# A change to a kernel

A Trainium2 kernel in Tile. Each change is traced through the code before it is run; then its result is given, and at the end why.

## The inputs

The reference program's inputs, by name, type and shape:

~~~text
x: float32 [64, 32, 256]
ctx_1024: float32 [64, 257, 256]
L0_xattn_Wq: float32 [256, 256]
L0_xattn_bq: float32 [256]
L0_xattn_Wk: float32 [256, 256]
L0_xattn_bk: float32 [256]
L0_xattn_Wv: float32 [256, 256]
L0_xattn_bv: float32 [256]
L0_xattn_Wo: float32 [256, 256]
L0_xattn_bo: float32 [256]
L0_attn_Wqkv: float32 [256, 768]
L0_attn_bqkv: float32 [768]
L0_attn_Wout: float32 [256, 256]
L0_attn_bout: float32 [256]
L0_attn_Wgate: float32 [256, 256]
L0_attn_bgate: float32 [256]
L0_attn_pos_bias: float32 [40, 16]
L0_ffn_w_gate: float32 [768, 256]
L0_ffn_w_up: float32 [768, 256]
L0_ffn_w_down: float32 [256, 768]
L1_xattn_Wq: float32 [256, 256]
L1_xattn_bq: float32 [256]
L1_xattn_Wk: float32 [256, 256]
L1_xattn_bk: float32 [256]
L1_xattn_Wv: float32 [256, 256]
L1_xattn_bv: float32 [256]
L1_xattn_Wo: float32 [256, 256]
L1_xattn_bo: float32 [256]
L1_attn_Wqkv: float32 [256, 768]
L1_attn_bqkv: float32 [768]
L1_attn_W1p: float32 [256, 64]
L1_attn_W2p: float32 [256, 64]
L1_attn_plucker_scale: float32 [16]
L1_attn_Wout: float32 [256, 256]
L1_attn_bout: float32 [256]
L1_ffn_w1_w: float32 [1024, 256]
L1_ffn_w1_s: float32 [1024]
L1_ffn_w2_w: float32 [1024, 256]
L1_ffn_w2_s: float32 [1024]
L1_ffn_h1_w: float32 [1024, 1024]
L1_ffn_h1_s: float32 [1024]
L1_ffn_h2_w: float32 [1024, 1024]
L1_ffn_h2_s: float32 [1024]
L1_ffn_w3_w: float32 [256, 1024]
L1_ffn_w3_s: float32 [256]
~~~

## The kernel

This version passes the check below. Parts that the changes do not touch are left out, as marked.

~~~python
from contextlib import ExitStack
import numpy as np
import concourse.bass as bass
import concourse.tile as tile
from concourse import bass_isa, mybir
from concourse._compat import with_exitstack
from concourse.masks import make_identity
F32 = mybir.dt.float32
F32R = mybir.dt.float32r
I32 = mybir.dt.int32
I16 = mybir.dt.int16
AF = mybir.ActivationFunctionType
ALU = mybir.AluOpType
AX = mybir.AxisListType
PSUM = bass.MemoryType.PSUM
B, L, D, S = 64, 32, 256, 257
H, HD = 16, 16
NT = B * L
P = 128
NTILE = NT // P
NST = NTILE // 4
ST = 4 * P
SK = S - 1
F0 = 768
F1 = 1024
NEG = -1.0e30
MAGIC = 12582912.0
QMAX = 32767.0
EPS = 1e-5
_COLS = {}
_n = 0
for _name, _w in (
    ("x0_bq", 2), ("x0_bk", 2), ("a0_bq", 2), ("a0_bk", 2), ("a0_bg", 2),
    ("x1_bq", 2), ("x1_bk", 2), ("a1_bq", 2), ("a1_bk", 2), ("plk", 1),
    ("w1_s", 8), ("w2_s", 8), ("h1_s", 8), ("h2_s", 8),
# ... lines 36 to 38 left out
NCOL = _n
_ROWS = {n: i for i, n in enumerate(
    ("x0_bv", "x0_bo", "a0_bv", "a0_bo", "x1_bv", "x1_bo", "a1_bv", "a1_bo", "w3_s"))}
NROW = len(_ROWS)
F1_W = (("f1_w1", 2, F1), ("f1_w2", 2, F1), ("f1_h1", 8, F1), ("f1_h2", 8, F1), ("f1_w3", 8, D))
M_H8, M_H16, M_CAUSAL, M_BATCH, M_J = 0, 8, 24, 56, 60
NMASK = M_J + 96
def bc(ap, axis, n):
    a = ap.unsqueeze(axis)
    shape = list(a.shape)
    shape[axis] = n
    return a.to_broadcast(shape)
@with_exitstack
def tile_perceiver(ctx: ExitStack, tc: tile.TileContext, d: dict, out: bass.AP):
    nc = tc.nc
    const = ctx.enter_context(tc.tile_pool(name="const", bufs=1))
    small = ctx.enter_context(tc.tile_pool(name="small", bufs=3))
    ps = {}
    def psum_plan(stack, **bufs):
        ps.clear()
        for tag, n in bufs.items():
            ps[tag] = stack.enter_context(
                tc.tile_pool(name=f"ps_{tag}", bufs=n, space=PSUM, reuse_waits="tile")
            )
    def bank(tag):
        tag = tag if tag in ps else "mm"
        return ps[tag].tile([P, 512], F32, tag=tag, name=tag)
    def mm_bank(i):
        return bank("mm") if i % 2 == 0 or "sc" not in ps else bank("sc")
    x = const.tile([P, NTILE, D], F32, tag="x", name="x")
    x_view = d["x"].rearrange("(t p) e -> p t e", p=P)
    for st in range(NST):
        nc.sync.dma_start(x[:, 4 * st : 4 * st + 4, :], x_view[:, 4 * st : 4 * st + 4, :])
    cols = const.tile([P, NCOL], F32, tag="cols", name="cols")
    nc.scalar.dma_start(cols, d["cols"])
    masks = const.tile([P, NMASK], F32, tag="masks", name="masks")
    nc.scalar.dma_start(masks, d["masks"])
    w3_s = const.tile([P, D], F32, tag="w3_s", name="w3_s")
# ... lines 77 to 80 left out
    rowp = upto_f1.enter_context(tc.tile_pool(name="rowp", bufs=1))
    rows = rowp.tile([P, NROW, D], F32, tag="rows", name="rows")
# ... lines 83 to 86 left out
    posb = posp.enter_context(tc.tile_pool(name="posp", bufs=1, side="right")).tile([P, H, L], F32, tag="posb", name="posb")
    nc.scalar.dma_start(posb.rearrange("p h s -> p (h s)"), d["posb"])
    ident = const.tile([P, P], F32, tag="ident", name="ident")
    make_identity(nc, ident)
    eps = const.tile([P, 1], F32, tag="eps", name="eps")
    nc.gpsimd.memset(eps, EPS)
    def col(name, i=0):
        a = _COLS[name][0] + i
        return cols[:, a : a + 1]
    def row(name):
        return rows[:, _ROWS[name], :]
    h8 = masks[:, M_H8 : M_H8 + 8]
# ... lines 99 to 102 left out
    posb2 = rowp.tile([P, 2, 2, 2, 4, L], F32, tag="posb2", name="posb2")
    posr = posb.rearrange("p (m r h) s -> p m r h s", m=2, r=2)
    for i2 in range(2):
        for m in range(2):
            for r in range(2):
                nc.vector.tensor_tensor(posb2[:, r, i2, m], posr[:, m, r], bc(causal, 1, 4), ALU.add)
    posb2 = posb2.rearrange("p r i m h s -> p (r i m h) s")
    posp.close()
    mask0 = bc(causal, 1, 32)
    h4 = const.tile([P, 4], F32, tag="h4", name="h4")
    nc.vector.tensor_tensor(h4, h8[:, 0:4], h8[:, 4:8], ALU.add)
    bias_of_head = {}
    for _b in ("x0_bk", "a0_bk", "a1_bk"):
        bh = const.tile([P, 2, 4], F32, tag=f"bh_{_b}", name=f"bh_{_b}")
        c0 = _COLS[_b][0]
        nc.vector.tensor_tensor(bh, bc(cols[:, c0 : c0 + 2], 2, 4), bc(h4, 1, 2), ALU.mult)
        bias_of_head[_b] = bh
    half_bg = const.tile([P, 2], F32, tag="half_bg", name="half_bg")
    a = _COLS["a0_bg"][0]
    nc.vector.tensor_scalar(half_bg, cols[:, a : a + 2], 0.5, None, ALU.mult)
    def load_w(pool, name, n, kt=2):
        w = pool.tile([P, kt, n], F32, tag=name, name=name)
        nc.sync.dma_start(w, d[name].rearrange("(k p) n -> p k n", p=P))
        return w
    def ln_stats(t0, n, tag):
        st6 = small.tile([P, n, 6], F32, tag=f"st6{tag}", name="st6", bufs=1)
        mv = small.tile([P, n, 2], F32, tag=f"mv{tag}", name="mv", bufs=2)
        for i in range(n):
            nc.vector.bn_stats(st6[:, i, :], x[:, t0 + i, :])
            nc.vector.bn_aggr(mv[:, i, :], st6[:, i, :])
        std = small.tile([P, n], F32, tag=f"std{tag}", name="std", bufs=1)
        nc.scalar.activation(std, mv[:, :, 1], AF.Sqrt, bias=eps)
        rstd = small.tile([P, n], F32, tag=f"rstd{tag}", name="rstd", bufs=2)
        nc.vector.reciprocal(rstd, std)
        return mv, rstd
    def ln_transposed(pool, t0, stats, i0, dst):
        mv, rstd = stats
        xns = []
        for i in range(4):
            xn = pool.tile([P, D], F32, tag="xn", name="xn", bufs=3)
            nc.vector.tensor_scalar(
                xn, x[:, t0 + i, :], mv[:, i0 + i, 0:1], rstd[:, i0 + i : i0 + i + 1],
                ALU.subtract, ALU.mult,
            )
            xns.append(xn)
        for k in range(2):
            pt = bank("tr" if "tr" in ps else "mm")
            for i in range(4):
                nc.tensor.transpose(
                    pt[:, i * P : (i + 1) * P], xns[i][:, k * P : (k + 1) * P], ident
                )
            nc.scalar.copy(dst[:, k, :], pt)
    def proj_T(w, c0, src, i):
        pm = mm_bank(i)
        for k in range(2):
            nc.tensor.matmul(
                pm, lhsT=w[:, k, c0 : c0 + P], rhs=src[:, k, :], start=(k == 0), stop=(k == 1)
            )
        return pm
    def proj_qk(pool, w, c0, src, bias, tag):
        o = pool.tile([P, 2, ST], F32, tag=tag, name=tag, bufs=2)
        for m in range(2):
            pm = proj_T(w, c0 + m * P, src, m)
            nc.scalar.activation(o[:, m, :], pm, AF.Identity, bias=col(bias, m))
        return o
    def proj_k_spread(pool, w, c0, src, bias):
        kb = pool.tile([P, 2, 16, 4, L], F32, tag="kb", name="kb", bufs=2)
        bh = bias_of_head[bias]
        for m in range(2):
            pm = proj_T(w, c0 + m * P, src, 0)
            for h in range(4):
                nc.scalar.activation(
                    kb[:, m, :, h, :],
                    pm.rearrange("p (b l) -> p b l", l=L),
                    AF.Identity,
                    bias=bh[:, m, h : h + 1],
                    scale=h4[:, h : h + 1],
                )
        return kb
    def row2(pool, name):
        r2 = pool.tile([P, 2, D], F32, tag="row2", name="row2", bufs=1)
        nc.gpsimd.tensor_copy(r2, bc(row(name), 1, 2))
        return r2
    def proj_v(w, c0, src, r2, vz):
        for p2 in range(2):
            pm = bank("mm")
            for i2 in range(2):
                i = 2 * p2 + i2
                for k in range(2):
                    nc.tensor.matmul(
                        pm[:, i2 * D : (i2 + 1) * D],
                        lhsT=src[:, k, i * P : (i + 1) * P],
                        rhs=w[:, k, c0 : c0 + D],
                        start=(k == 0), stop=(k == 1),
                    )
            nc.vector.tensor_tensor(
                vz[:, 2 * p2 : 2 * p2 + 2].rearrange("p i q c e -> p (i q) c e")[:, :, 0:3:2, :],
                pm.rearrange("p (q c e) -> p q c e", c=2, e=HD),
                r2.rearrange("p i (q c e) -> p (i q) c e", c=2, e=HD),
                ALU.add,
            )
    def pair_scores(qT, kb, ip, extra=None):
        sc = ps["sc2"].tile([P, 2, 512], F32, tag="sc2", name="sc2")
        for i2 in range(2):
            i = 2 * ip + i2
            c0 = i2 * 256
            if extra is not None:
                lT, jbs = extra
                jb = jbs[i2].rearrange("p b (m r h) s -> p b r m (h s)", m=2, r=2)
                for b in range(4):
                    at = i * P + b * L
                    for r in range(2):
                        nc.tensor.matmul(
                            sc[b * L : (b + 1) * L, r, c0 : c0 + 256],
                            lhsT=lT[:, at : at + L],
                            rhs=jb[:, b, r],
                            start=True, stop=False,
                        )
            for m in range(2):
                for b in range(4):
                    at = i * P + b * L
                    for r in range(2):
                        rs = slice(64 * r, 64 * r + 64)
                        nc.tensor.matmul(
                            sc[b * L : (b + 1) * L, r, c0 + m * P : c0 + (m + 1) * P],
                            lhsT=qT[rs, m, at : at + L],
                            rhs=kb[rs, m, 4 * i + b].rearrange("p h s -> p (h s)"),
                            start=extra is None, stop=extra is None or m == 1,
                        )
        return sc
    def pair_weights(pool, sc, mask):
        sm = pool.tile([P, 32, L], F32, tag="sm", name="sm", bufs=2)
        nc.vector.tensor_tensor(
            sm, sc.rearrange("p r (x s) -> p (r x) s", s=L), mask, ALU.add
        )
        mx = small.tile([P, 32], F32, tag="mx", name="mx")
        nc.vector.tensor_reduce(mx, sm, AX.X, ALU.max)
        nc.vector.tensor_tensor(sm, sm, bc(mx, 2, L), ALU.subtract)
        pe = sm
        nc.scalar.activation(pe, sm, AF.Exp)
        yield
        sums = small.tile([P, 32], F32, tag="sums", name="sums")
        nc.vector.tensor_reduce(sums, pe, AX.X, ALU.add)
        rec = small.tile([P, 32], F32, tag="rec2", name="rec2")
        nc.vector.reciprocal(rec, sums)
        nc.vector.tensor_tensor(pe, pe, bc(rec, 2, L), ALU.mult)
        pt = pool.tile([P, 32, L], F32, tag="pt", name="pt", bufs=1)
        nc.vector.transpose(
            pt.rearrange("p x l -> p (x l)"), pe.rearrange("p x l -> p (x l)")
        )
        pb = pool.tile([P, 32, 4, L], F32, tag="pb", name="pb", bufs=2)
        for b in range(4):
            nc.scalar.activation(pb[:, :, b, :], pt, AF.Copy, scale=bmask[:, b : b + 1])
        return pb
    def pair_out(pool, t, ip, pb, vz, w, gate=None):
        po = bank("o")
        for i2 in range(2):
            for m in range(2):
                for h2 in range(2):
                    for j in range(4):
                        h8 = 2 * j + h2
                        nc.tensor.matmul(
                            po[32 * j : 32 * j + 32, i2 * 256 + m * P : i2 * 256 + (m + 1) * P],
                            lhsT=vz[:, 2 * ip + i2, 4 * m + j, h2 : h2 + 2, :].rearrange(
                                "p c e -> p (c e)"
                            ),
                            rhs=pb[:, (h8 // 4) * 16 + i2 * 8 + m * 4 + h8 % 4].rearrange(
                                "p b l -> p (b l)"
                            ),
                            start=(h2 == 0), stop=(h2 == 1),
                        )
        oT = pool.tile([P, 2, 2, P], F32, tag="oT2", name="oT2", bufs=2)
        if gate is None:
            nc.scalar.copy(oT, po.rearrange("p (i m n) -> p i m n", i=2, m=2))
        else:
            nc.vector.tensor_tensor(
                oT, po.rearrange("p (i m n) -> p i m n", i=2, m=2),
                gate.rearrange("p m (i n) -> p i m n", i=2), ALU.mult,
            )
        yield
        py = bank("o")
        for i2 in range(2):
            for m in range(2):
                nc.tensor.matmul(
                    py[:, i2 * D : (i2 + 1) * D], lhsT=oT[:, i2, m, :], rhs=w[:, m, :],
                    start=(m == 0), stop=(m == 1),
                )
        xs = x[:, t : t + 2, :]
        nc.vector.tensor_tensor(xs, py.rearrange("p (i e) -> p i e", i=2), xs, ALU.add)
    def pair(pool, st, ip, qT, kb, vz, mask, w, gate=None, extra=None):
        sc = pair_scores(qT, kb, ip, extra)
        pb = yield from pair_weights(pool, sc, mask)
        yield from pair_out(pool, 4 * st + 2 * ip, ip, pb, vz, w, gate)
    def pair_pipeline(prelude, pair_, aside=None):
        going = []
        def step():
            for gen in list(going):
                if next(gen, going) is going:
                    going.remove(gen)
        now = prelude(0)
        for st in range(NST):
            for ip in range(2):
                going.append(pair_(st, ip, now))
                step()
                if aside is not None:
                    next(aside, None)
                    next(aside, None)
                if ip == 0 and st + 1 < NST:
                    ahead = prelude(st + 1)
            now = ahead
        while going:
            step()
    def add_row(st, name):
        xs = x[:, 4 * st : 4 * st + 4, :]
        nc.gpsimd.tensor_tensor(xs, xs, bc(row(name), 1, 4), ALU.add)
    def value_tiles(pool):
        vzs = []
        for n in range(2):
            vz = pool.tile([P, 4, 8, 3, HD], F32, tag=f"vz{n}", name=f"vz{n}", bufs=1)
            nc.gpsimd.memset(vz, 0.0)
            vzs.append(vz)
        return vzs
    NF = F0 // P
    upto_x1 = ExitStack()
    w_f0 = upto_x1.enter_context(tc.tile_pool(name="w_f0", bufs=1, side="right"))
    wupT = w_f0.tile([P, 2, F0], F32, tag="wupT", name="wupT")
    wgtT = w_f0.tile([P, 2, F0], F32, tag="wgtT", name="wgtT")
    wdnT = w_f0.tile([P, NF, D], F32, tag="wdnT", name="wdnT")
    def dequantize(pool):
        for name, dst, no, ni in (
            ("f0_gt", wgtT, F0, D), ("f0_up", wupT, F0, D), ("f0_dn", wdnT, D, F0),
        ):
            a = no // P
            w = pool.tile([P, a, ni], F32, tag="w", name="w", bufs=1)
            nc.sync.dma_start(w, d[name].rearrange("(a p) i -> p a i", p=P))
            nb = a * ni // 32
            wb = w.rearrange("p a (n e) -> p (a n) e", e=32)
            yield
            s = pool.tile([P, nb], F32, tag="s", name="s", bufs=1)
            nc.vector.tensor_reduce(s, wb, AX.X, ALU.max, apply_absolute_value=True)
            nc.vector.tensor_scalar(s, s, 1.0 / 7.0, 1e-12, ALU.mult, ALU.max)
            rs = pool.tile([P, nb], F32, tag="rs", name="rs", bufs=1)
            nc.vector.reciprocal(rs, s)
            yield
            nc.vector.tensor_tensor(wb, wb, bc(rs, 2, 32), ALU.mult)
            nc.vector.tensor_scalar(w, w, MAGIC, MAGIC, ALU.add, ALU.subtract)
            yield
            nc.vector.tensor_tensor(wb, wb, bc(s, 2, 32), ALU.mult)
            flat = dst.rearrange("p k n -> p (k n)")
            blocks = [(k, j) for k in range(ni // P) for j in range(a)]
            for n0 in range(0, len(blocks), 4):
                yield
                pt = bank("mm")
                for n, (k, j) in enumerate(blocks[n0 : n0 + 4]):
                    nc.tensor.transpose(
                        pt[:, n * P : (n + 1) * P], w[:, j, k * P : (k + 1) * P], ident
                    )
                nc.scalar.copy(flat[:, n0 * P : (n0 + 4) * P], pt)
    with (
        ExitStack() as psx,
        tc.tile_pool(name="w_l0", bufs=1) as wp,
        tc.tile_pool(name="l0", bufs=1) as pool,
    ):
        psum_plan(psx, mm=2, o=2, sc2=2)
        dequantizing = dequantize(pool)
        x0_wk = load_w(wp, "x0_wk", D)
        c_view = d["ctx32T"].rearrange("(k p) n -> p k n", p=P)
        def load_c(st):
            if st < NST:
                cTs[st] = wp.tile([P, 2, ST], F32, tag="cT", name="cT", bufs=2)
                nc.sync.dma_start(cTs[st], c_view[:, :, st * ST : (st + 1) * ST])
        cTs = {}
        load_c(0)
        x0_wq = load_w(wp, "x0_wq", D)
        x0_wv = load_w(wp, "x0_wv", D)
        x0_wo = load_w(wp, "x0_wo", D)
        load_c(1)
        a0_wqkv = load_w(wp, "a0_wqkv", 3 * D)
        a0_wg = load_w(wp, "a0_wg", D)
        a0_wo = load_w(wp, "a0_wo", D)
        vzs = value_tiles(pool)
        stats = ln_stats(0, NTILE, "all")
        r2 = row2(pool, "x0_bv")
        def prelude_x0(st, r2=r2):
            xT = pool.tile([P, 2, ST], F32, tag="xT", name="xT", bufs=2)
            ln_transposed(pool, 4 * st, stats, 4 * st, xT)
            add_row(st, "x0_bo")
            cs = cTs[st]
            kb = proj_k_spread(pool, x0_wk, 0, cs, "x0_bk")
            qT = proj_qk(pool, x0_wq, 0, xT, "x0_bq", "qT")
            proj_v(x0_wv, 0, cs, r2, vzs[st % 2])
            load_c(st + 2)
            return kb, qT
        def pair_x0(st, ip, pre):
            kb, qT = pre
            return pair(pool, st, ip, qT, kb, vzs[st % 2], mask0, x0_wo)
        pair_pipeline(prelude_x0, pair_x0, dequantizing)
        r2 = row2(pool, "a0_bv")
        def prelude_a0(st, r2=r2):
            xT = pool.tile([P, 2, ST], F32, tag="xT", name="xT", bufs=2)
            ln_transposed(pool, 4 * st, ln_stats(4 * st, 4, "st"), 0, xT)
            add_row(st, "a0_bo")
            kb = proj_k_spread(pool, a0_wqkv, D, xT, "a0_bk")
            qT = proj_qk(pool, a0_wqkv, 0, xT, "a0_bq", "qT")
            gate = pool.tile([P, 2, ST], F32, tag="gate", name="gate", bufs=2)
            for m in range(2):
                pm = proj_T(a0_wg, m * P, xT, m)
                nc.scalar.activation(
                    gate[:, m, :], pm, AF.Tanh, bias=half_bg[:, m : m + 1], scale=0.5
                )
            nc.vector.tensor_scalar(gate, gate, 0.5, 0.5, ALU.mult, ALU.add)
            proj_v(a0_wqkv, 2 * D, xT, r2, vzs[st % 2])
            return kb, qT, gate
        def pair_a0(st, ip, pre):
            kb, qT, gate = pre
            return pair(
                pool, st, ip, qT, kb, vzs[st % 2], posb2, a0_wo,
                gate[:, :, ip * 2 * P : (ip + 1) * 2 * P],
            )
        pair_pipeline(prelude_a0, pair_a0, dequantizing)
        for _ in dequantizing:
            pass
    w_l1 = upto_f1.enter_context(tc.tile_pool(name="w_l1", bufs=1, reuse_waits="tile"))
    x1_wq = load_w(w_l1, "x1_wq", D)
    x1_wk = load_w(w_l1, "x1_wk", D)
    x1_wv = load_w(w_l1, "x1_wv", D)
    x1_wo = load_w(w_l1, "x1_wo", D)
    a1_wqkv = load_w(w_l1, "a1_wqkv", 3 * D)
    a1_wp = load_w(w_l1, "a1_wp", P)
    a1_wo = load_w(w_l1, "a1_wo", D)
    ps4 = ExitStack()
    psum_plan(ps4, pp=3, o=2)
    magic = const.tile([P, 1], F32, tag="magic", name="magic")
    nc.gpsimd.memset(magic, MAGIC)
    def wide():
        return ps["pp"].tile([P, 2, ST], F32, tag="pp", name="pp")
    def low(t):
        return t.bitcast(I16).rearrange("p (n two) -> p n two", two=2)[:, :, 0]
    def absmax(dst, src):
        nc.vector.tensor_reduce(dst, src, AX.X, ALU.max, apply_absolute_value=True)
    with tc.tile_pool(name="f0", bufs=1, reuse_waits="tile") as pool:
        def scale_of(mx, tag, pre=None):
            m1 = small.tile([P, 1], F32, tag="m1", name="m1")
            nc.vector.tensor_reduce(m1, mx, AX.X, ALU.max)
            m2 = small.tile([P, 1], F32, tag="m2", name="m2")
            nc.gpsimd.partition_all_reduce(m2, m1, P, bass_isa.ReduceOp.max)
            s = small.tile([P, 1], F32, tag=f"s{tag}", name="s", bufs=1)
            if pre is not None:
                nc.vector.tensor_tensor(m2, m2, pre, ALU.mult)
            nc.vector.tensor_scalar(s, m2, 1.0 / QMAX, 1e-12, ALU.mult, ALU.max)
            r = small.tile([P, 1], F32, tag=f"r{tag}", name="r", bufs=1)
            nc.vector.reciprocal(r, s)
            if pre is not None:
                nc.vector.tensor_tensor(r, r, pre, ALU.mult)
            return s, r
        xT = pool.tile([P, NST, 2, ST], F32, tag="xT", name="xT")
        mx = small.tile([P, NST], F32, tag="mx_x", name="mx_x", bufs=1)
        for st in range(NST):
            mv, rstd = ln_stats(4 * st, 4, "st")
            xns = []
            for i in range(4):
                xn = pool.tile([P, D], F32, tag="xn", name="xn", bufs=8)
                nc.vector.tensor_scalar(
                    xn, x[:, 4 * st + i, :], mv[:, i, 0:1], rstd[:, i : i + 1],
                    ALU.subtract, ALU.mult,
                )
                xns.append(xn)
            pt = wide()
            for k in range(2):
                for i in range(4):
                    nc.tensor.transpose(
                        pt[:, k, i * P : (i + 1) * P], xns[i][:, k * P : (k + 1) * P], ident
                    )
            nc.scalar.copy(xT[:, st], pt)
            absmax(mx[:, st : st + 1], pt.rearrange("p k n -> p (k n)"))
        sx, rx = scale_of(mx, "x")
        for st in range(NST):
            xs = xT[:, st].rearrange("p k n -> p (k n)")
            nc.vector.tensor_scalar(xs, xs, rx, MAGIC, ALU.mult, ALU.add)
            nc.vector.tensor_scalar(xs, xs, MAGIC, sx, ALU.subtract, ALU.mult)
        NC = 2 * NF
        u = pool.tile([P, NF, NT], F32, tag="u", name="u")
        g = pool.tile([P, NF, NT], F32, tag="g", name="g")
        def chunk(t, c):
            return t[:, c // 2, (c % 2) * 1024 : (c % 2 + 1) * 1024]
        def project(w, t, c, mx):
            m, n2 = c // 2, c % 2
            pm = wide()
            for i in range(2):
                for k in range(2):
                    nc.tensor.matmul(
                        pm[:, i, :], lhsT=w[:, k, m * P : (m + 1) * P],
                        rhs=xT[:, 2 * n2 + i, k, :], start=(k == 0), stop=(k == 1),
                    )
            pm = pm.rearrange("p i n -> p (i n)")
            nc.scalar.copy(chunk(t, c), pm)
            absmax(mx[:, c : c + 1], pm)
        mx = small.tile([P, NC], F32, tag="mx_g", name="mx", bufs=1)
        for c in range(NC):
            project(wgtT, g, c, mx)
        sg, rg = scale_of(mx, "g")
        mxu = small.tile([P, NC], F32, tag="mx_u", name="mx", bufs=1)
        mxh = small.tile([P, NC], F32, tag="mx_h", name="mx", bufs=1)
        for c in range(NC):
            project(wupT, u, c, mxu)
            gm = chunk(g, c)
            nc.scalar.activation(gm, gm, AF.Identity, bias=magic, scale=rg)
            sig = pool.tile([P, 1024], F32, tag="sig", name="sig", bufs=3)
            nc.scalar.activation(sig, low(gm), AF.Sigmoid, scale=sg)
            nc.vector.tensor_scalar(sig, sig, 192.0, 192.0 + 65535.0 / 65536.0, ALU.add, ALU.min)
            nc.vector.scalar_tensor_tensor(gm, sig, 192.0, low(gm), ALU.subtract, ALU.mult)
            absmax(mxh[:, c : c + 1], gm)
        su, ru = scale_of(mxu, "u")
        sh, rh = scale_of(mxh, "h", sg)
        mx = small.tile([P, NC], F32, tag="mx_o", name="mx", bufs=1)
        for c in range(NC):
            gm, um = chunk(g, c), chunk(u, c)
            nc.scalar.activation(um, um, AF.Identity, bias=magic, scale=ru)
            nc.scalar.activation(gm, gm, AF.Identity, bias=magic, scale=rh)
            nc.vector.tensor_tensor(um, low(gm), low(um), ALU.mult)
            absmax(mx[:, c : c + 1], um)
        shu = small.tile([P, 1], F32, tag="shu", name="shu", bufs=1)
        nc.vector.tensor_tensor(shu, sh, su, ALU.mult)
        so, ro = scale_of(mx, "o", shu)
        for n in range(NST):
            for m3 in range(2):
                um = u[:, 3 * m3 : 3 * m3 + 3, n * ST : (n + 1) * ST]
                if n == 0:
                    nc.vector.tensor_scalar(um, um, ro, MAGIC, ALU.mult, ALU.add)
                else:
                    nc.scalar.activation(um, um, AF.Identity, bias=magic, scale=ro)
                nc.vector.tensor_scalar(um, um, MAGIC, None, ALU.subtract)
            for t in range(4 * n, 4 * n + 4, 2):
                po = bank("o")
                for i in range(2):
                    for m in range(NF):
                        nc.tensor.matmul(
                            po[:, i * D : (i + 1) * D],
                            lhsT=u[:, m, (t + i) * P : (t + i + 1) * P], rhs=wdnT[:, m, :],
# ... lines 542 to 548 left out
    psum_plan(ps4, s4=1, mm=3, o=1)
    w_f1a = ctx.enter_context(tc.tile_pool(name="w_f1a", bufs=1, side="right", reuse_waits="tile"))
    f1_first = {}
    ctx_v = d["ctxT"].rearrange("(k p) b s -> p k b s", p=P)
    with tc.tile_pool(name="x1", bufs=1, reuse_waits="tile") as pool:
        bv2 = pool.tile([P, 2, D], F32, tag="bv2", name="bv2")
        nc.gpsimd.tensor_copy(bv2, bc(row("x1_bv"), 1, 2))
        h2m = pool.tile([P, 2], F32, tag="h2m", name="h2m")
        nc.vector.tensor_reduce(h2m, h8.rearrange("p (r h) -> p h r", h=2), AX.X, ALU.add)
        h2one = pool.tile([P, 2], F32, tag="h2one", name="h2one")
        nc.vector.tensor_scalar(h2one, h2m, 4.0, None, ALU.mult)
        cts = {}
        def load_ctx(b2):
            if b2 < B // 2:
                cts[b2] = pool.tile([P, 2, 2, S], F32, tag="ct", name="ct", bufs=4)
                for k in range(2):
                    nc.sync.dma_start(cts[b2][:, k], ctx_v[:, k, 2 * b2 : 2 * b2 + 2, :])
        for b2 in range(3):
            load_ctx(b2)
        lost = small.tile([P, 22], F32, tag="lost", name="lost", bufs=1)
        def check_weights():
            c = 0
            for name, kt, n in F1_W:
                v = d[name].rearrange("(k p) n -> p k n", p=P)
                step = F1 // n
                for k in range(0, kt, step):
                    w = pool.tile([P, step, n], F32, tag="wck", name="wck", bufs=2)
                    nc.sync.dma_start(w, v[:, k : k + step, :])
                    if kt == 2:
                        if name not in f1_first:
                            f1_first[name] = w_f1a.tile([P, kt, n], F32R, tag=name, name=name)
                        r = f1_first[name][:, k : k + step, :]
                    else:
                        r = pool.tile([P, step, n], F32R, tag="wckr", name="wckr", bufs=2)
# ... lines 583 to 591 left out
        def spread2(qT, i):
            qb = pool.tile([P, 2, 4, 2, L], F32, tag="qb", name="qb", bufs=2)
            for m in range(2):
                nc.vector.tensor_tensor(
                    qb[:, m],
                    bc(qT[:, m, i * P : (i + 1) * P].rearrange("p (b l) -> p b l", b=4), 2, 2),
                    bc(bc(h2m, 1, 4), 3, L),
                    ALU.mult,
                )
            return qb
        def last_values(t):
            cx = pool.tile([P, 2, 4, L], F32, tag="cx", name="cx", bufs=2)
# ... lines 604 to 612 left out
            vx = pool.tile([P, D], F32, tag="vx", name="vx", bufs=2)
            nc.vector.tensor_tensor(vx, pm[:, :D], row("x1_bv"), ALU.add)
            return vx
        def attend(b, qb):
            j = b % 4
            ct = cts[b // 2][:, :, b % 2, :]
            kb = pool.tile([P, 2, S], F32, tag="kb", name="kb", bufs=2)
# ... lines 620 to 627 left out
            vb = pool.tile([P, 2, D], F32, tag="vb", name="vb", bufs=3)
# ... lines 629 to 636 left out
            sc = ps["s4"].tile([P, 4, 512], F32, tag="s4", name="s4")
# ... lines 638 to 646 left out
            nm = small.tile([P, 4], F32, tag="nm", name="nm", bufs=3)
            nc.vector.tensor_reduce(nm, sc[:, :, :S], AX.X, ALU.max, negate=True)
            pe = pool.tile([P, 4, S], F32, tag="pe", name="pe", bufs=2)
            sums = small.tile([P, 4], F32, tag="sums4", name="sums", bufs=3)
# ... lines 651 to 655 left out
            rec = small.tile([P, 4], F32, tag="rec4", name="rec", bufs=3)
# ... lines 657 to 660 left out
        def weigh(b, pe, vb, po, px):
            j = b % 4
            pT = pool.tile([P, 2, 4, P], F32, tag="pT", name="pT", bufs=2)
# ... lines 664 to 687 left out
        def close(t, po, px, vx):
            tmp = pool.tile([P, H, HD], F32, tag="tmpx", name="tmpx", bufs=2)
# ... lines 690 to 693 left out
            o1 = pool.tile([P, 2, 4, L], F32, tag="o1", name="o1", bufs=2)
# ... lines 695 to 708 left out
            oT = pool.tile([P, 2, P], F32, tag="oT", name="oT", bufs=2)
# ... lines 710 to 720 left out
        def queries(st):
            xT = pool.tile([P, 2, ST], F32, tag="xT", name="xT", bufs=2)
            ln_transposed(pool, 4 * st, ln_stats(4 * st, 4, "st"), 0, xT)
            add_row(st, "x1_bo")
            return proj_qk(pool, x1_wq, 0, xT, "x1_bq", "qT")
        pending, closing = None, iter(())
        qT = queries(0)
        for t in range(NTILE):
            qb = spread2(qT, t % 4)
            po = None
            px = pool.tile([P, H], F32, tag="px", name="px", bufs=2)
# ... lines 732 to 756 left out
    with ExitStack() as psx, tc.tile_pool(name="a1", bufs=1, reuse_waits="tile") as pool:
        psum_plan(psx, mm=2, o=2, sc2=2)
        vzs = value_tiles(pool)
        NP = 4 * H
        def lines_of(st, xT):
            p1 = pool.tile([P, 4, 64], F32, tag="p1", name="p1")
            p2 = pool.tile([P, 4, 64], F32, tag="p2", name="p2")
# ... lines 764 to 775 left out
            ln = pool.tile([P, NP, 6], F32, tag="ln", name="ln")
            tmp = pool.tile([P, NP, 6], F32, tag="lt", name="lt")
# ... lines 778 to 788 left out
            ss = pool.tile([P, NP], F32, tag="ss", name="ss", bufs=2)
# ... lines 790 to 792 left out
            rn = pool.tile([P, NP], F32, tag="rn", name="rn", bufs=2)
# ... lines 794 to 799 left out
            lT = pool.tile([96, ST], F32, tag="lT", name="lT", bufs=2)
# ... lines 801 to 803 left out
            jT = pool.tile([96, ST], F32, tag="jT", name="jT", bufs=2)
            nc.scalar.activation(jT, pj[:96, :], AF.Copy, scale=col("plk")[:96])
            return lT, jT
        r2 = row2(pool, "a1_bv")
        def prelude_a1(st, r2=r2):
            xT = pool.tile([P, 2, ST], F32, tag="xT", name="xT")
            ln_transposed(pool, 4 * st, ln_stats(4 * st, 4, "st"), 0, xT)
            add_row(st, "a1_bo")
            lT, jT = lines_of(st, xT)
            kb = proj_k_spread(pool, a1_wqkv, D, xT, "a1_bk")
            qT = proj_qk(pool, a1_wqkv, 0, xT, "a1_bq", "qT")
            proj_v(a1_wqkv, 2 * D, xT, r2, vzs[st % 2])
            return kb, qT, lT, jT
        def pair_a1(st, ip, pre):
            kb, qT, lT, jT = pre
            jbs = []
            for i in (2 * ip, 2 * ip + 1):
                jb = pool.tile([96, 4, H, L], F32, tag="jb", name="jb", bufs=2)
# ... lines 822 to 830 left out
    MF = F1 // P
    out_v = out.rearrange("(t p) e -> p t e", p=P)
    lost1 = small.tile([P, 1], F32, tag="lost1", name="lost1", bufs=1)
    nc.vector.tensor_reduce(lost1, lost, AX.X, ALU.max)
    lost2 = small.tile([P, 1], F32, tag="lost2", name="lost2", bufs=1)
    nc.gpsimd.partition_all_reduce(lost2, lost1, P, bass_isa.ReduceOp.max)
    flag = small.tile([P, 1], I32, tag="flag", name="flag", bufs=1)
# ... lines 838 to 840 left out
    def add_out(pool, t, po):
        y = pool.tile([P, D], F32, tag="y", name="y", bufs=2)
        nc.vector.tensor_tensor(y, po[:, :D], w3_s, ALU.mult)
        nc.vector.tensor_tensor(y, y, x[:, t, :], ALU.add)
        nc.sync.dma_start(out_v[:, t, :], y)
    def feed_forward_exact(ctx):
        psum_plan(ctx, tr=2, mm=4, o=2)
        wp = ctx.enter_context(tc.tile_pool(name="w_f1", bufs=1))
        pool = ctx.enter_context(tc.tile_pool(name="f1", bufs=1))
        w = dict(f1_first)
        for name, kt, n in F1_W[2:]:
            w[name] = wp.tile([P, kt, n], F32R, tag=name, name=name)
            v = d[name].rearrange("(k p) n -> p k n", p=P)
            step = F1 // n
            for k in range(0, kt, step):
                c = pool.tile([P, step, n], F32, tag="raw", name="raw", bufs=4)
                nc.sync.dma_start(c, v[:, k : k + step, :])
                nc.any.tensor_copy(w[name][:, k : k + step, :], c)
        def mm2(pm, w, k0, c0, hl, n, kt):
            for k in range(kt):
                for part in range(2):
                    nc.tensor.matmul(
                        pm, lhsT=w[:, k, c0 : c0 + P], rhs=hl[k][:, part, :],
                        start=(k == 0 and part == 0), stop=(k == kt - 1 and part == 1),
                    )
        def split(src, dst):
            nc.vector.tensor_copy(dst[:, 0, :], src)
            nc.vector.tensor_tensor(dst[:, 1, :], src, dst[:, 0, :].bitcast(F32), ALU.subtract)
        def parts():
            return pool.tile([P, 2, ST], F32R, tag="hl", name="hl", bufs=15)
        for st in range(NST):
            mv, rstd = ln_stats(4 * st, 4, "st")
            xns = []
            for i in range(4):
                xn = pool.tile([P, D], F32, tag="xn", name="xn", bufs=4)
# ... lines 876 to 881 left out
            for k in range(2):
# ... lines 883 to 887 left out
                hl = pool.tile([P, 2, ST], F32R, tag="xT", name="xT", bufs=2)
# ... lines 889 to 892 left out
            for m in range(MF):
# ... lines 894 to 897 left out
                sl = pool.tile([P, ST], F32, tag="sl", name="sl", bufs=2)
# ... lines 899 to 905 left out
            for name, sc in (("f1_h1", "h1_s"), ("f1_h2", "h2_s")):
                hn = []
                for m in range(MF):
                    pm = bank("mm")
                    mm2(pm, w[name], 0, m * P, h, ST, MF)
                    g = pool.tile([P, ST], F32, tag="sl", name="g", bufs=2)
# ... lines 912 to 926 left out
    def feed_forward(ctx):
        psum_plan(ctx, tr=2, mm=2, sc=2, o=2)
        wp = ctx.enter_context(tc.tile_pool(name="w_f1", bufs=1))
        pool = ctx.enter_context(tc.tile_pool(name="f1", bufs=1))
        w = {name: load_w(wp, name, n, kt=kt) for name, kt, n in F1_W}
        for st in range(NST):
            xT = pool.tile([P, 2, ST], F32, tag="xT", name="xT", bufs=1)
            ln_transposed(pool, 4 * st, ln_stats(4 * st, 4, "st"), 0, xT)
            h = pool.tile([P, MF, ST], F32, tag="h", name="h", bufs=2)
            for m in range(MF):
                pa = proj_T(w["f1_w1"], m * P, xT, 0)
                sl = pool.tile([P, ST], F32, tag="sl", name="sl", bufs=2)
# ... lines 939 to 943 left out
            for name, sc in (("f1_h1", "h1_s"), ("f1_h2", "h2_s")):
                hn = pool.tile([P, MF, ST], F32, tag="h", name="h", bufs=2)
# ... lines 946 to 968 left out
def _masks():
    m = np.zeros((P, NMASK), np.float32)
    p = np.arange(P)
    m[p, M_H8 + p // HD] = 0.25
    m[p[:96], M_H16 + p[:96] // 6] = 1.0
    m[:, M_CAUSAL : M_CAUSAL + L] = np.where(np.arange(L)[None] <= (p % L)[:, None], 0.0, NEG)
    m[p, M_BATCH + p // L] = 1.0
    for c, sign in enumerate((1.0, -1.0, 1.0, 1.0, -1.0, 1.0)):
        for h in range(H):
            m[6 * h + c, M_J + 6 * h + 5 - c] = sign
    return m
def _layout(a):
    T = np.ascontiguousarray
# ... lines 982 to 1018 left out
def kernel(**inputs):
# ... lines 1020 to 1023 left out
    for name, a in _layout({k: np.asarray(v) for k, v in inputs.items()}).items():
        a = np.ascontiguousarray(a)
        arrays[f"in_{name}_dram"] = a
        aps[name] = nc.dram_tensor(
            f"in_{name}_dram", a.shape, mybir.dt.from_np(a.dtype), kind="ExternalInput"
        ).ap()
    out = nc.dram_tensor("out_0_dram", (NT, D), F32, kind="ExternalOutput").ap()
# ... lines 1031 to 1035 left out
~~~

## The check

Each version is built for the chip and then run in the instruction-level simulator with its race detector on. The run must end, and the outputs must be finite and agree with the reference within bounds. A version can fail by a data race, a semaphore race, a deadlock, NaN or inf, wrong values, a read of memory that it has not written, or a refusal by the build. The simulator fills memory that was never written with NaN and refuses most reads of bytes that still belong to an earlier tile. Tile gives a tile its slot at its first write; tiles of one tag take their slots in the order in which the code first writes them, while other ready work may be reordered; a deadlock over slots is found when the kernel is built. The race detector takes semaphore waits and drains, with what follows from them, as order. Queue order serves between TensorE's matmuls and transposes, except in the row-tile case below; on another engine it does not order a compute instruction's write after an earlier compute instruction's read, whatever the distance. It also counts as data races, when nothing orders them, two engines on one PSUM bank and 32-partition quadrant, reads included; two matmuls from different row tiles of one tiling mode into one bank and quadrant; and two Pool instructions in which different Q7 cores both read or both write the same 16 partitions, the cores being counted from each operand's start partition. A wait on an engine's compute instruction covers its earlier compute instructions. Most reads of SBUF or PSUM bytes last written under another tensor's name are refused, padding included.

## Change 1, to the kernel above

~~~diff
--- before.py
+++ after.py
@@ -67,8 +67,9 @@
         return bank("mm") if i % 2 == 0 or "sc" not in ps else bank("sc")
     x = const.tile([P, NTILE, D], F32, tag="x", name="x")
     x_view = d["x"].rearrange("(t p) e -> p t e", p=P)
-    for st in range(NST):
-        nc.sync.dma_start(x[:, 4 * st : 4 * st + 4, :], x_view[:, 4 * st : 4 * st + 4, :])
+    def load_x(n):
+        nc.sync.dma_start(x[:, 2 * n : 2 * n + 2, :], x_view[:, 2 * n : 2 * n + 2, :])
+    load_x(0)
     cols = const.tile([P, NCOL], F32, tag="cols", name="cols")
     nc.scalar.dma_start(cols, d["cols"])
     masks = const.tile([P, NMASK], F32, tag="masks", name="masks")
@@ -180,11 +181,11 @@
                 )
         return kb
     def row2(pool, name):
-        r2 = pool.tile([P, 2, D], F32, tag="row2", name="row2", bufs=1)
+        r2 = pool.tile([P, 2, D], F32, tag=f"r_{name}", name="row2", bufs=1)
         nc.gpsimd.tensor_copy(r2, bc(row(name), 1, 2))
         return r2
-    def proj_v(w, c0, src, r2, vz):
-        for p2 in range(2):
+    def proj_v(w, c0, src, r2, vz, np2=2):
+        for p2 in range(np2):
             pm = bank("mm")
             for i2 in range(2):
                 i = 2 * p2 + i2
@@ -328,6 +329,8 @@
     wupT = w_f0.tile([P, 2, F0], F32, tag="wupT", name="wupT")
     wgtT = w_f0.tile([P, 2, F0], F32, tag="wgtT", name="wgtT")
     wdnT = w_f0.tile([P, NF, D], F32, tag="wdnT", name="wdnT")
+    f0_xT = w_f0.tile([P, NST, 2, ST], F32, tag="f0_xT", name="f0_xT")
+    f0_mx = w_f0.tile([P, NTILE // 2], F32, tag="f0_mx", name="f0_mx")
     def dequantize(pool):
         for name, dst, no, ni in (
             ("f0_gt", wgtT, F0, D), ("f0_up", wupT, F0, D), ("f0_dn", wdnT, D, F0),
@@ -358,68 +361,160 @@
                         pt[:, n * P : (n + 1) * P], w[:, j, k * P : (k + 1) * P], ident
                     )
                 nc.scalar.copy(flat[:, n0 * P : (n0 + 4) * P], pt)
+    def absmax(dst, src):
+        nc.vector.tensor_reduce(dst, src, AX.X, ALU.max, apply_absolute_value=True)
     with (
         ExitStack() as psx,
         tc.tile_pool(name="w_l0", bufs=1) as wp,
         tc.tile_pool(name="l0", bufs=1) as pool,
     ):
-        psum_plan(psx, mm=2, o=2, sc2=2)
-        dequantizing = dequantize(pool)
+        psum_plan(psx, mm=3, o=1, sc2=2)
+        NP2 = NTILE // 2
+        c_view = d["ctx32T"].rearrange("(k p) n -> p k n", p=P)
+        cTs = {}
+        def load_c(n):
+            if n < NP2:
+                cTs[n] = wp.tile([P, 2, 2 * P], F32, tag="cT", name="cT", bufs=3)
+                nc.sync.dma_start(cTs[n], c_view[:, :, n * 2 * P : (n + 1) * 2 * P])
+        x0_wq = load_w(wp, "x0_wq", D)
+        load_c(0)
         x0_wk = load_w(wp, "x0_wk", D)
-        c_view = d["ctx32T"].rearrange("(k p) n -> p k n", p=P)
-        def load_c(st):
-            if st < NST:
-                cTs[st] = wp.tile([P, 2, ST], F32, tag="cT", name="cT", bufs=2)
-                nc.sync.dma_start(cTs[st], c_view[:, :, st * ST : (st + 1) * ST])
-        cTs = {}
-        load_c(0)
-        x0_wq = load_w(wp, "x0_wq", D)
         x0_wv = load_w(wp, "x0_wv", D)
+        load_x(1)
+        load_c(1)
         x0_wo = load_w(wp, "x0_wo", D)
-        load_c(1)
+        load_x(2)
+        load_c(2)
+        load_x(3)
         a0_wqkv = load_w(wp, "a0_wqkv", 3 * D)
         a0_wg = load_w(wp, "a0_wg", D)
         a0_wo = load_w(wp, "a0_wo", D)
-        vzs = value_tiles(pool)
-        stats = ln_stats(0, NTILE, "all")
-        r2 = row2(pool, "x0_bv")
-        def prelude_x0(st, r2=r2):
-            xT = pool.tile([P, 2, ST], F32, tag="xT", name="xT", bufs=2)
-            ln_transposed(pool, 4 * st, stats, 4 * st, xT)
-            add_row(st, "x0_bo")
-            cs = cTs[st]
-            kb = proj_k_spread(pool, x0_wk, 0, cs, "x0_bk")
-            qT = proj_qk(pool, x0_wq, 0, xT, "x0_bq", "qT")
-            proj_v(x0_wv, 0, cs, r2, vzs[st % 2])
-            load_c(st + 2)
-            return kb, qT
-        def pair_x0(st, ip, pre):
-            kb, qT = pre
-            return pair(pool, st, ip, qT, kb, vzs[st % 2], mask0, x0_wo)
-        pair_pipeline(prelude_x0, pair_x0, dequantizing)
-        r2 = row2(pool, "a0_bv")
-        def prelude_a0(st, r2=r2):
-            xT = pool.tile([P, 2, ST], F32, tag="xT", name="xT", bufs=2)
-            ln_transposed(pool, 4 * st, ln_stats(4 * st, 4, "st"), 0, xT)
-            add_row(st, "a0_bo")
-            kb = proj_k_spread(pool, a0_wqkv, D, xT, "a0_bk")
-            qT = proj_qk(pool, a0_wqkv, 0, xT, "a0_bq", "qT")
-            gate = pool.tile([P, 2, ST], F32, tag="gate", name="gate", bufs=2)
-            for m in range(2):
-                pm = proj_T(a0_wg, m * P, xT, m)
+        for n in range(4, NP2):
+            load_x(n)
+        dequantizing = dequantize(pool)
+        vzs = []
+        for n in range(4):
+            vz = pool.tile([P, 2, 8, 3, HD], F32, tag=f"vz{n}", name=f"vz{n}", bufs=1)
+            nc.gpsimd.memset(vz, 0.0)
+            vzs.append(vz)
+        r2_x0 = row2(pool, "x0_bv")
+        r2_a0 = row2(pool, "a0_bv")
+        def norm_T(n, dst, mx=None):
+            mv, rstd = ln_stats(2 * n, 2, "pr")
+            xns = []
+            for i in range(2):
+                xn = pool.tile([P, D], F32, tag="xn", name="xn", bufs=3)
+                nc.vector.tensor_scalar(
+                    xn, x[:, 2 * n + i, :], mv[:, i, 0:1], rstd[:, i : i + 1],
+                    ALU.subtract, ALU.mult,
+                )
+                xns.append(xn)
+            pt = bank("mm")
+            for k in range(2):
+                for i in range(2):
+                    nc.tensor.transpose(
+                        pt[:, k * 2 * P + i * P : k * 2 * P + (i + 1) * P],
+                        xns[i][:, k * P : (k + 1) * P], ident,
+                    )
+            nc.scalar.copy(dst, pt.rearrange("p (k n) -> p k n", k=2))
+            if mx is not None:
+                absmax(mx, pt)
+        def proj2(w, c0, src):
+            pm = bank("mm")
+            for m in range(2):
+                for k in range(2):
+                    nc.tensor.matmul(
+                        pm[:, m * 2 * P : (m + 1) * 2 * P],
+                        lhsT=w[:, k, c0 + m * P : c0 + (m + 1) * P], rhs=src[:, k, :],
+                        start=(k == 0), stop=(k == 1),
+                    )
+            return pm.rearrange("p (m n) -> p m n", m=2)
+        def queries2(w, c0, src, bias):
+            pm = proj2(w, c0, src)
+            q = pool.tile([P, 2, 2 * P], F32, tag="qT", name="qT", bufs=2)
+            for m in range(2):
+                nc.scalar.activation(q[:, m, :], pm[:, m], AF.Identity, bias=col(bias, m))
+            return q
+        def keys2(w, c0, src, bias):
+            pm = proj2(w, c0, src)
+            kb = pool.tile([P, 2, 8, 4, L], F32, tag="kb", name="kb", bufs=2)
+            bh = bias_of_head[bias]
+            for m in range(2):
+                for h in range(4):
+                    nc.scalar.activation(
+                        kb[:, m, :, h, :], pm[:, m].rearrange("p (b l) -> p b l", l=L),
+                        AF.Identity, bias=bh[:, m, h : h + 1], scale=h4[:, h : h + 1],
+                    )
+            return kb
+        def add_row2(n, name):
+            xs = x[:, 2 * n : 2 * n + 2, :]
+            nc.gpsimd.tensor_tensor(xs, xs, bc(row(name), 1, 2), ALU.add)
+        slot = [0]
+        def next_vz():
+            slot[0] += 1
+            return vzs[slot[0] % 4]
+        def pair_x0(n):
+            xT = pool.tile([P, 2, 2 * P], F32, tag="xT", name="xT", bufs=2)
+            norm_T(n, xT)
+            add_row2(n, "x0_bo")
+            vz = next_vz()
+            cs = cTs[n]
+            proj_v(x0_wv, 0, cs, r2_x0, vz, 1)
+            qT = queries2(x0_wq, 0, xT, "x0_bq")
+            kb = keys2(x0_wk, 0, cs, "x0_bk")
+            load_c(n + 3)
+            yield
+            yield from attend2(n, qT, kb, vz, mask0, x0_wo)
+        def pair_a0(n):
+            xT = pool.tile([P, 2, 2 * P], F32, tag="xT", name="xT", bufs=2)
+            norm_T(n, xT)
+            add_row2(n, "a0_bo")
+            vz = next_vz()
+            proj_v(a0_wqkv, 2 * D, xT, r2_a0, vz, 1)
+            qT = queries2(a0_wqkv, 0, xT, "a0_bq")
+            gate = pool.tile([P, 2, 2 * P], F32, tag="gate", name="gate", bufs=4)
+            pm = proj2(a0_wg, 0, xT)
+            for m in range(2):
                 nc.scalar.activation(
-                    gate[:, m, :], pm, AF.Tanh, bias=half_bg[:, m : m + 1], scale=0.5
+                    gate[:, m, :], pm[:, m], AF.Tanh, bias=half_bg[:, m : m + 1], scale=0.5
                 )
             nc.vector.tensor_scalar(gate, gate, 0.5, 0.5, ALU.mult, ALU.add)
-            proj_v(a0_wqkv, 2 * D, xT, r2, vzs[st % 2])
-            return kb, qT, gate
-        def pair_a0(st, ip, pre):
-            kb, qT, gate = pre
-            return pair(
-                pool, st, ip, qT, kb, vzs[st % 2], posb2, a0_wo,
-                gate[:, :, ip * 2 * P : (ip + 1) * 2 * P],
-            )
-        pair_pipeline(prelude_a0, pair_a0, dequantizing)
+            kb = keys2(a0_wqkv, D, xT, "a0_bk")
+            yield
+            yield from attend2(n, qT, kb, vz, posb2, a0_wo, gate)
+        def attend2(n, qT, kb, vz, mask, w, gate=None):
+            sc = pair_scores(qT, kb, 0)
+            weights = pair_weights(pool, sc, mask)
+            next(weights)
+            yield
+            pb = None
+            try:
+                next(weights)
+            except StopIteration as done:
+                pb = done.value
+            yield
+            yield from pair_out(pool, 2 * n, 0, pb, vz, w, gate)
+        order = [("x", 0), ("x", 1), ("x", 2), ("x", 3)]
+        for n in range(4):
+            order += [("a", n), ("x", n + 4)]
+        order += [("a", n) for n in range(4, 8)]
+        gens = [pair_x0(n) if k == "x" else pair_a0(n) for k, n in order]
+        def go(i):
+            if 0 <= i < len(gens):
+                next(gens[i], None)
+        go(0)
+        for s in range(len(gens) + 3):
+            go(s - 1)
+            go(s)
+            go(s - 2)
+            go(s + 1)
+            go(s - 2)
+            if 3 <= s and order[s - 3][0] == "a":
+                n = order[s - 3][1]
+                norm_T(n, f0_xT[:, n // 2, :, (n % 2) * 2 * P : (n % 2 + 1) * 2 * P], f0_mx[:, n : n + 1])
+            if s > 0:
+                next(dequantizing, None)
+                next(dequantizing, None)
         for _ in dequantizing:
             pass
     w_l1 = upto_f1.enter_context(tc.tile_pool(name="w_l1", bufs=1, reuse_waits="tile"))
@@ -438,8 +533,6 @@
         return ps["pp"].tile([P, 2, ST], F32, tag="pp", name="pp")
     def low(t):
         return t.bitcast(I16).rearrange("p (n two) -> p n two", two=2)[:, :, 0]
-    def absmax(dst, src):
-        nc.vector.tensor_reduce(dst, src, AX.X, ALU.max, apply_absolute_value=True)
     with tc.tile_pool(name="f0", bufs=1, reuse_waits="tile") as pool:
         def scale_of(mx, tag, pre=None):
             m1 = small.tile([P, 1], F32, tag="m1", name="m1")
@@ -455,27 +548,8 @@
             if pre is not None:
                 nc.vector.tensor_tensor(r, r, pre, ALU.mult)
             return s, r
-        xT = pool.tile([P, NST, 2, ST], F32, tag="xT", name="xT")
-        mx = small.tile([P, NST], F32, tag="mx_x", name="mx_x", bufs=1)
-        for st in range(NST):
-            mv, rstd = ln_stats(4 * st, 4, "st")
-            xns = []
-            for i in range(4):
-                xn = pool.tile([P, D], F32, tag="xn", name="xn", bufs=8)
-                nc.vector.tensor_scalar(
-                    xn, x[:, 4 * st + i, :], mv[:, i, 0:1], rstd[:, i : i + 1],
-                    ALU.subtract, ALU.mult,
-                )
-                xns.append(xn)
-            pt = wide()
-            for k in range(2):
-                for i in range(4):
-                    nc.tensor.transpose(
-                        pt[:, k, i * P : (i + 1) * P], xns[i][:, k * P : (k + 1) * P], ident
-                    )
-            nc.scalar.copy(xT[:, st], pt)
-            absmax(mx[:, st : st + 1], pt.rearrange("p k n -> p (k n)"))
-        sx, rx = scale_of(mx, "x")
+        xT = f0_xT
+        sx, rx = scale_of(f0_mx, "x")
         for st in range(NST):
             xs = xT[:, st].rearrange("p k n -> p (k n)")
             nc.vector.tensor_scalar(xs, xs, rx, MAGIC, ALU.mult, ALU.add)
~~~

### Trace

**Step 1. The hunks in order.**
- x load: four 4-tile DMAs become `load_x(n)` over tiles `2n:2n+2`. Only `load_x(0)` is issued at the old place.
- `row2`: the tag becomes `r_{name}`. `proj_v` gains `np2`.
- Pool `w_f0` gains `f0_xT` and `f0_mx`. `absmax` moves earlier.
- PSUM plan in layer 0: `mm=3, o=1, sc2=2`. `cT` becomes [P,2,256] with 3 slots.
- Four `vz` tiles of [P,2,8,3,16], plus new helpers `norm_T`, `proj2`, `queries2`, `keys2`, `add_row2`, `next_vz`.
- `pair_x0` and `pair_a0` become staged generators, with `attend2` and the `go` schedule. The f0 normalisation is done inside it.
- Phase f0 loses its LN loop and reads `f0_xT` and `f0_mx`.

**Step 2. Is all of x loaded?** NT=2048, so NTILE=16 and NP2=8. The calls are 0, then 1, 2, 3, then `for n in range(4, NP2)`. These cover tiles 0:2 up to 14:16, each once, all issued before any generator runs. Each generator's `bn_stats` read of x follows its DMA in code, so the dependency is recorded.

**Step 3. Stages of one generator.** A is the front up to the first `yield`. B is `pair_scores` and `next(weights)`, which stops after Exp. C is the second `next(weights)`, where `StopIteration` delivers `done.value`, the `pb`; the `try` catches it inside the generator. D is `pair_out` up to its yield. E is `py` and the x update. The end of the generator is absorbed by `next(gens[i], None)`.

**Step 4. The schedule by hand.** The initial `go(0)` gives gen 0 A.
- s=0: gen 0 B, gen 1 A.
- s=1: gen 0 C, gen 1 B, gen 2 A.
- s=2: gen 1 C, gen 2 B, gen 0 D, gen 3 A, gen 0 E.
- In general: A(i) at s=i-1, B at i, C at i+1, D and E at i+2.
- s=15: `go(16)` is stopped by the bound. s=17: gen 15 D and E. s=18: only the last f0 norm.

Every generator gets exactly five calls.

**Step 5. Does an a-pair start before its x-pair has ended?** E(j) at j+2 precedes A(i) at i-1 when j is at most i-4. E and A in one step would be wrong, since A comes first there. The order is x0 x1 x2 x3 a0 x4 a1 x5 a2 x6 a3 x7 a4 a5 a6 a7. The distances are a0: 4-0; a1: 6-1; a2: 8-2; a3: 10-3; a4: 12-5=7; a5: 13-7=6; a6: 14-9=5; a7: 15-11=4. The smallest is 4, so a0 and a7 just meet the bound: E(11) at s=13, A(15) at s=14.

**Step 6. The f0 norm.** It runs at s=j+3 for an a-generator j, and E(j) was at j+2. Indices 4 to 15 are met at s=7 to 18, and `range(19)` ends at 18. All n from 0 to 7 occur. The destination for n=7 is `f0_xT[:, 3, :, 256:512]`, and `f0_mx[:, 7:8]`. Every column of both is written before `scale_of(f0_mx, "x")`. Nothing changes x between that norm and f0, because each tile pair belongs to one a-generator. The maximum over pieces equals the former maximum.

**Step 7. vz reuse.** Gen i takes `vzs[(i + 1) % 4]`. Gen i+4 overwrites it in A at s=i+3, after D(i) at s=i+2. The tile is written through and not reallocated, so a WAR edge is tracked. Is the middle 16-column part still zero? The write goes to `0:3:2` of the c axis, so part 1 keeps its memset. With `np2=1`, `vz[:, 0:2]` is the whole tile, and `pair_out` with ip=0 reads `vz[:, 0]` and `vz[:, 1]`.

**Step 8. Slots held over yields.**
- `qT`, `kb`: A(i+1) at s=i comes after B(i); two slots suffice.
- `sm`: C(s-1) is before B(s); two suffice.
- `pb`: C(s-1) is before D(s-2), so two are alive, and bufs=2. The third is first written in the next step, after D(s-2).
- `gate`: alive from A(i) to D(i) at s=i+2. A(i+3) follows D(i) in that step, so at most three are alive against bufs=4.
- `oT2`: D and E of the same step; fine.
- `cT`: `load_c(n + 3)` stands after `keys2`, the last reader of `cTs[n]`. Three slots, and loads 0 to 7 each precede their user.
- `pt`, `xn`, `xT`, small `mv`/`rstd`: used within one stage.

Every release thus hangs on instructions earlier in code than the next tile's first write.

**Step 9. Can o=1 deadlock?** `po` is last read by the `oT` operation before the yield, and `py` is first written afterwards. Between them only A(s+1) runs, which takes mm banks. The order is po, py, po, py. No cycle arises.

**Step 10. PSUM.** mm 3 + o 1 + sc2 2×2 banks = 8, the whole of PSUM. In `proj2`, columns 0:256 run k=0 with start and k=1, and only then does m=1 issue start. That clears the bank's bits after the first group has ended, which the Trainium skill's PSUM page allows, since only bits are cleared and not data. In `norm_T` both ScalarE and VectorE read `pt`; Tile serialises two engines on one bank. Score matmuls still send r=0 and r=1, the two row tiles, to different banks.

**Step 11. Shapes.** `pair_scores(qT, kb, 0)`: `at` runs to 128+96=224, inside 256, and `4 * i + b` runs to 7, inside kb's 8. In `keys2`, `pm[:, m]` is 256 = 8×32, matching `kb[:, m, :, h, :]`. The transposes place k at `k * 2 * P`, matching `"p (k n) -> p k n"`. The full `gate` [P,2,256] splits as i=2, n=128, the same extent as the former slice. A pair is 256 tokens, or 8 whole batches, so the ctx columns `n * 2 * P` match.

**Step 12. Space.** In layer 0: kb -16384, xT -4096, qT -4096, cT 12288 to... correction: cT was 2×4096=8192 and is now 3×2048=6144, so -2048. vz stays 12288, gate stays 8192, the row tiles add 2048, and `w_f0` adds about 16416. The net is near -8 KiB. In f0, xT leaves the pool and xn (8 KiB) goes. The close of `upto_x1` is in a left-out part.

**Step 13. Removed names and engine rules.** `stats` and `cs` were local to layer 0. `absmax` is defined before both uses. `vzs` is rebuilt in a1, where `row2` returns its own tile under `r_a1_bv`. The Pool operations `add_row2`, memset and copy touch only SBUF over all partitions from partition 0, so the core split is the same in each. `dequantize` is still drained inside the pools' scope, and its mm banks never cross a yield.

**Step 14. Weighing.** No fault is found. The riskiest accesses are A of a7 reading x tiles 14 and 15, closed by the order list's distance of 4, and the read of `f0_xT`, closed by `range(len(gens) + 3)`. Some risk remains in the unseen closing of pools. The forecast is that the version passes.

Verdict before the run: it passes the check (chance of passing: 88 in 100).

### Result

The version passed the check.

## Why change 1 passed

A near version deadlocked:

~~~text
DeadlockException: Deadlock detected!
Tile row2_166 (needed by I-167, InstTensorCopy from kernel.py::185) is waiting for a slot of tag 'row2' (without tag= or offset=, a tile's tag is its name) of pool 'l0' (bufs=1); all of that tag's slots are held by row2_164.
Tile w_1374 (needed by I-1375, InstDMACopy from kernel.py::340) is waiting for a slot of tag 'w' (without tag= or offset=, a tile's tag is its name) of pool 'l0' (bufs=1); all of that tag's slots are held by w_881.
[cut]
~~~

From that version to this one:

~~~diff
--- before.py
+++ after.py
@@ -182,5 +182,5 @@
         return kb
     def row2(pool, name):
-        r2 = pool.tile([P, 2, D], F32, tag="row2", name="row2", bufs=1)
+        r2 = pool.tile([P, 2, D], F32, tag=f"r_{name}", name="row2", bufs=1)
         nc.gpsimd.tensor_copy(r2, bc(row(name), 1, 2))
         return r2
~~~

The riskiest place is the pair of value-bias tiles. `r2_x0 = row2(pool, "x0_bv")` and `r2_a0 = row2(pool, "a0_bv")` are both written before any generator runs, and both stay in use while x- and a-pairs interleave. The last reader of `r2_x0` is the `proj_v` of x7, index 11 in `order`. The first reader of `r2_a0` is the `proj_v` of a0, index 4. With `tag=f"r_{name}"` each tile has its own slot, so neither waits for the other.

In the near version both carry tag `row2` with `bufs=1`. The message says `row2_166` waits for the slot held by `row2_164`. That slot is freed only after x7's read. x7 cannot get there: the `proj_v` adds of a0, a1 and a2, all before x7 in `order`, need `row2_166`, and their `bank("mm")` tiles, as many as `mm=3` gives, are held until those adds, while tiles of the tag are first written in code order. This link is likely, since the message is cut before it. The wait of `w_1374` on `w_881` is likely a consequence, since its lines are the same in the version that passed and its work also needs `mm` banks.

In the earlier kernel the same tag was safe because `r2 = row2(pool, "a0_bv")` stood after `pair_pipeline(prelude_x0, pair_x0, dequantizing)`, with every x0 reader earlier in code. The deciding rule, a slot being held until its tile's last reader, comes from the code's tags and the message.

On a chip. No chip run of this version is shown, and a pass in the simulator leaves that open.

The trace in hindsight. The forecast was right. Step 8 decided most of it, by checking slots held over yields, together with the stage schedule of step 4 and the distances of step 5, whose smallest is 4. Yet step 8 lists `qT`, `kb`, `sm`, `pb`, `gate`, `oT2` and `cT` and leaves out the `row2` tiles, which are written once before the interleaving and read across it, and which the near version put on one slot. Steps 1, 12 and 13 mention their tag or bytes without asking what one slot would do. The space sum recounts to -8160 bytes, near -8 KiB as stated. The result settles the doubt of steps 12 and 14 about the unseen closing of pools, for the build and simulator only.

To carry over. When two phases that ran one after the other are interleaved, check each tile made once per phase: if two such tiles share a tag with `bufs=1`, the second's first write waits for the first's last reader, which now stands after readers of the second.
